# Pacing of the embedding-row gathers on the GpSimd queue

A Trainium2 kernel in raw Bass, reviewed for correctness before it was run.

## The reference

~~~python
import numpy as np
import jax
import jax.numpy as jnp
def _softmax(x, axis=-1):
    return jax.nn.softmax(x, axis=axis)
def _gelu(x):
    return jax.nn.gelu(x, approximate=True)
def _silu(x):
    return jax.nn.silu(x)
def _sigmoid(x):
    return jax.nn.sigmoid(x)
def _layernorm(x, axis=-1, eps=1e-05):
    m = jnp.mean(x, axis=axis, keepdims=True)
    v = jnp.var(x, axis=axis, keepdims=True)
    return (x - m) / jnp.sqrt(v + eps)
def _scatter_add(tgt, idx, src, axis=0):
    return tgt.at[idx].add(src)
def _segment_sum(src, seg, n):
    return jax.ops.segment_sum(src, seg, n)
kernel_name = 'mk_dlrm_tower_d1_rec_r8_b513ad'
def setup_inputs(seed: int=0):
    np.random.seed(seed)
    _w = jnp.asarray
    def _rec_inputs():
        import jax
        import jax.numpy as jnp
        _tk = jax.random.key(seed)
        dense_ctx = jax.random.normal(jax.random.fold_in(_tk, 190), (2048, 16), jnp.float32)
        ids = jnp.stack([jax.random.randint(jax.random.fold_in(_tk, 200 + f), (2048,), 0, v, jnp.int32) for f, v in enumerate([125000, 125000, 125000, 1000, 1000, 1250, 1250, 12500, 1250, 12500, 1250, 1250, 1250, 1250, 1000, 1000, 12500, 12500, 12500, 1000, 1250, 1250, 12500, 1250, 1250, 1000, 12500, 1250, 1250, 1000, 1000, 1000, 1000, 1000, 1250, 1250, 1000, 1000, 1250, 1000])], axis=1)
        tbl_0 = 0.05 * jax.random.normal(jax.random.fold_in(_tk, 500 + 0), (125000, 64), jnp.float32)
        tbl_1 = 0.05 * jax.random.normal(jax.random.fold_in(_tk, 500 + 1), (125000, 64), jnp.float32)
        tbl_2 = 0.05 * jax.random.normal(jax.random.fold_in(_tk, 500 + 2), (125000, 64), jnp.float32)
        tbl_3 = 0.05 * jax.random.normal(jax.random.fold_in(_tk, 500 + 3), (1000, 64), jnp.float32)
        tbl_4 = 0.05 * jax.random.normal(jax.random.fold_in(_tk, 500 + 4), (1000, 64), jnp.float32)
        tbl_5 = 0.05 * jax.random.normal(jax.random.fold_in(_tk, 500 + 5), (1250, 64), jnp.float32)
        tbl_6 = 0.05 * jax.random.normal(jax.random.fold_in(_tk, 500 + 6), (1250, 64), jnp.float32)
        tbl_7 = 0.05 * jax.random.normal(jax.random.fold_in(_tk, 500 + 7), (12500, 64), jnp.float32)
        tbl_8 = 0.05 * jax.random.normal(jax.random.fold_in(_tk, 500 + 8), (1250, 64), jnp.float32)
        tbl_9 = 0.05 * jax.random.normal(jax.random.fold_in(_tk, 500 + 9), (12500, 64), jnp.float32)
        tbl_10 = 0.05 * jax.random.normal(jax.random.fold_in(_tk, 500 + 10), (1250, 64), jnp.float32)
        tbl_11 = 0.05 * jax.random.normal(jax.random.fold_in(_tk, 500 + 11), (1250, 64), jnp.float32)
        tbl_12 = 0.05 * jax.random.normal(jax.random.fold_in(_tk, 500 + 12), (1250, 64), jnp.float32)
        tbl_13 = 0.05 * jax.random.normal(jax.random.fold_in(_tk, 500 + 13), (1250, 64), jnp.float32)
        tbl_14 = 0.05 * jax.random.normal(jax.random.fold_in(_tk, 500 + 14), (1000, 64), jnp.float32)
        tbl_15 = 0.05 * jax.random.normal(jax.random.fold_in(_tk, 500 + 15), (1000, 64), jnp.float32)
        tbl_16 = 0.05 * jax.random.normal(jax.random.fold_in(_tk, 500 + 16), (12500, 64), jnp.float32)
        tbl_17 = 0.05 * jax.random.normal(jax.random.fold_in(_tk, 500 + 17), (12500, 64), jnp.float32)
        tbl_18 = 0.05 * jax.random.normal(jax.random.fold_in(_tk, 500 + 18), (12500, 64), jnp.float32)
        tbl_19 = 0.05 * jax.random.normal(jax.random.fold_in(_tk, 500 + 19), (1000, 64), jnp.float32)
        tbl_20 = 0.05 * jax.random.normal(jax.random.fold_in(_tk, 500 + 20), (1250, 64), jnp.float32)
        tbl_21 = 0.05 * jax.random.normal(jax.random.fold_in(_tk, 500 + 21), (1250, 64), jnp.float32)
        tbl_22 = 0.05 * jax.random.normal(jax.random.fold_in(_tk, 500 + 22), (12500, 64), jnp.float32)
        tbl_23 = 0.05 * jax.random.normal(jax.random.fold_in(_tk, 500 + 23), (1250, 64), jnp.float32)
        tbl_24 = 0.05 * jax.random.normal(jax.random.fold_in(_tk, 500 + 24), (1250, 64), jnp.float32)
        tbl_25 = 0.05 * jax.random.normal(jax.random.fold_in(_tk, 500 + 25), (1000, 64), jnp.float32)
        tbl_26 = 0.05 * jax.random.normal(jax.random.fold_in(_tk, 500 + 26), (12500, 64), jnp.float32)
        tbl_27 = 0.05 * jax.random.normal(jax.random.fold_in(_tk, 500 + 27), (1250, 64), jnp.float32)
        tbl_28 = 0.05 * jax.random.normal(jax.random.fold_in(_tk, 500 + 28), (1250, 64), jnp.float32)
        tbl_29 = 0.05 * jax.random.normal(jax.random.fold_in(_tk, 500 + 29), (1000, 64), jnp.float32)
        tbl_30 = 0.05 * jax.random.normal(jax.random.fold_in(_tk, 500 + 30), (1000, 64), jnp.float32)
        tbl_31 = 0.05 * jax.random.normal(jax.random.fold_in(_tk, 500 + 31), (1000, 64), jnp.float32)
        tbl_32 = 0.05 * jax.random.normal(jax.random.fold_in(_tk, 500 + 32), (1000, 64), jnp.float32)
        tbl_33 = 0.05 * jax.random.normal(jax.random.fold_in(_tk, 500 + 33), (1000, 64), jnp.float32)
        tbl_34 = 0.05 * jax.random.normal(jax.random.fold_in(_tk, 500 + 34), (1250, 64), jnp.float32)
        tbl_35 = 0.05 * jax.random.normal(jax.random.fold_in(_tk, 500 + 35), (1250, 64), jnp.float32)
        tbl_36 = 0.05 * jax.random.normal(jax.random.fold_in(_tk, 500 + 36), (1000, 64), jnp.float32)
        tbl_37 = 0.05 * jax.random.normal(jax.random.fold_in(_tk, 500 + 37), (1000, 64), jnp.float32)
        tbl_38 = 0.05 * jax.random.normal(jax.random.fold_in(_tk, 500 + 38), (1250, 64), jnp.float32)
        tbl_39 = 0.05 * jax.random.normal(jax.random.fold_in(_tk, 500 + 39), (1000, 64), jnp.float32)
        _rk = jax.random.fold_in(_tk, 7)
        W_top1 = 0.0354441 * jax.random.normal(jax.random.fold_in(_tk, 801), (796, 512), jnp.float32)
        W_top2 = 0.0441942 * jax.random.normal(jax.random.fold_in(_tk, 802), (512, 256), jnp.float32)
        W_top3 = 0.0625 * jax.random.normal(jax.random.fold_in(_tk, 803), (256, 1), jnp.float32)
        b_top1 = jnp.zeros((512,), jnp.float32)
        b_top2 = jnp.zeros((256,), jnp.float32)
        return (dense_ctx, ids, tbl_0, tbl_1, tbl_2, tbl_3, tbl_4, tbl_5, tbl_6, tbl_7, tbl_8, tbl_9, tbl_10, tbl_11, tbl_12, tbl_13, tbl_14, tbl_15, tbl_16, tbl_17, tbl_18, tbl_19, tbl_20, tbl_21, tbl_22, tbl_23, tbl_24, tbl_25, tbl_26, tbl_27, tbl_28, tbl_29, tbl_30, tbl_31, tbl_32, tbl_33, tbl_34, tbl_35, tbl_36, tbl_37, tbl_38, tbl_39, W_top1, b_top1, W_top2, b_top2, W_top3)
    dense_ctx, ids, tbl_0, tbl_1, tbl_2, tbl_3, tbl_4, tbl_5, tbl_6, tbl_7, tbl_8, tbl_9, tbl_10, tbl_11, tbl_12, tbl_13, tbl_14, tbl_15, tbl_16, tbl_17, tbl_18, tbl_19, tbl_20, tbl_21, tbl_22, tbl_23, tbl_24, tbl_25, tbl_26, tbl_27, tbl_28, tbl_29, tbl_30, tbl_31, tbl_32, tbl_33, tbl_34, tbl_35, tbl_36, tbl_37, tbl_38, tbl_39, W_top1, b_top1, W_top2, b_top2, W_top3 = _rec_inputs()
    def _L0_rec_setup():
        import jax, jax.numpy as jnp
        import numpy as np
        B, N, E = (1024, 40, 64)
        P = N * (N - 1) // 2
        def _pair_indices(n):
            row, col = ([], [])
            for i in range(n - 1):
                for j in range(i + 1, n):
                    row.append(i)
                    col.append(j)
            return (np.asarray(row), np.asarray(col))
        key = jax.random.key(seed)
        k1, k2 = jax.random.split(key)
        inputs = jax.random.normal(k1, (B, N, E), dtype=jnp.float32)
        std = float(np.sqrt(2.0 / (E + E)))
        param = jax.random.normal(k2, (E, P, E), dtype=jnp.float32) * std
        return {'inputs': inputs, 'param': param}
    _L0_rec_all = _L0_rec_setup()
    _L0_rec_in = {k: v for k, v in _L0_rec_all.items() if k in ('param',)}
    del _L0_rec_all
    return {'dense_ctx': dense_ctx, 'ids': ids, 'tbl_0': tbl_0, 'tbl_1': tbl_1, 'tbl_2': tbl_2, 'tbl_3': tbl_3, 'tbl_4': tbl_4, 'tbl_5': tbl_5, 'tbl_6': tbl_6, 'tbl_7': tbl_7, 'tbl_8': tbl_8, 'tbl_9': tbl_9, 'tbl_10': tbl_10, 'tbl_11': tbl_11, 'tbl_12': tbl_12, 'tbl_13': tbl_13, 'tbl_14': tbl_14, 'tbl_15': tbl_15, 'tbl_16': tbl_16, 'tbl_17': tbl_17, 'tbl_18': tbl_18, 'tbl_19': tbl_19, 'tbl_20': tbl_20, 'tbl_21': tbl_21, 'tbl_22': tbl_22, 'tbl_23': tbl_23, 'tbl_24': tbl_24, 'tbl_25': tbl_25, 'tbl_26': tbl_26, 'tbl_27': tbl_27, 'tbl_28': tbl_28, 'tbl_29': tbl_29, 'tbl_30': tbl_30, 'tbl_31': tbl_31, 'tbl_32': tbl_32, 'tbl_33': tbl_33, 'tbl_34': tbl_34, 'tbl_35': tbl_35, 'tbl_36': tbl_36, 'tbl_37': tbl_37, 'tbl_38': tbl_38, 'tbl_39': tbl_39, 'W_top1': W_top1, 'b_top1': b_top1, 'W_top2': W_top2, 'b_top2': b_top2, 'W_top3': W_top3, 'L0_rec_param': _L0_rec_in['param']}
def reference(dense_ctx, ids, tbl_0, tbl_1, tbl_2, tbl_3, tbl_4, tbl_5, tbl_6, tbl_7, tbl_8, tbl_9, tbl_10, tbl_11, tbl_12, tbl_13, tbl_14, tbl_15, tbl_16, tbl_17, tbl_18, tbl_19, tbl_20, tbl_21, tbl_22, tbl_23, tbl_24, tbl_25, tbl_26, tbl_27, tbl_28, tbl_29, tbl_30, tbl_31, tbl_32, tbl_33, tbl_34, tbl_35, tbl_36, tbl_37, tbl_38, tbl_39, W_top1, b_top1, W_top2, b_top2, W_top3, L0_rec_param):
    import jax
    import jax.numpy as jnp
    def _L0_rec_ref(inputs, param):
        import jax, jax.numpy as jnp
        import numpy as np
        B, N, E = (1024, 40, 64)
        P = N * (N - 1) // 2
        def _pair_indices(n):
            row, col = ([], [])
            for i in range(n - 1):
                for j in range(i + 1, n):
                    row.append(i)
                    col.append(j)
            return (np.asarray(row), np.asarray(col))
        n = inputs.shape[1]
        rowidx, colidx = _pair_indices(n)
        p = inputs[:, rowidx]
        q = inputs[:, colidx]
        out = jnp.einsum('bie,fie,bif->bi', p, param, q)
        return out[:, None, :]
    e = jnp.stack([tbl_0[ids[:, 0]], tbl_1[ids[:, 1]], tbl_2[ids[:, 2]], tbl_3[ids[:, 3]], tbl_4[ids[:, 4]], tbl_5[ids[:, 5]], tbl_6[ids[:, 6]], tbl_7[ids[:, 7]], tbl_8[ids[:, 8]], tbl_9[ids[:, 9]], tbl_10[ids[:, 10]], tbl_11[ids[:, 11]], tbl_12[ids[:, 12]], tbl_13[ids[:, 13]], tbl_14[ids[:, 14]], tbl_15[ids[:, 15]], tbl_16[ids[:, 16]], tbl_17[ids[:, 17]], tbl_18[ids[:, 18]], tbl_19[ids[:, 19]], tbl_20[ids[:, 20]], tbl_21[ids[:, 21]], tbl_22[ids[:, 22]], tbl_23[ids[:, 23]], tbl_24[ids[:, 24]], tbl_25[ids[:, 25]], tbl_26[ids[:, 26]], tbl_27[ids[:, 27]], tbl_28[ids[:, 28]], tbl_29[ids[:, 29]], tbl_30[ids[:, 30]], tbl_31[ids[:, 31]], tbl_32[ids[:, 32]], tbl_33[ids[:, 33]], tbl_34[ids[:, 34]], tbl_35[ids[:, 35]], tbl_36[ids[:, 36]], tbl_37[ids[:, 37]], tbl_38[ids[:, 38]], tbl_39[ids[:, 39]]], axis=1)
    z = _L0_rec_ref(e, L0_rec_param)
    z = z.reshape(z.shape[0], -1)
    h = jnp.concatenate([z, dense_ctx], axis=1)
    h = jnp.maximum(h @ W_top1 + b_top1, 0.0)
    h = jnp.maximum(h @ W_top2 + b_top2, 0.0)
    y = h @ W_top3
    return y
_drawn_inputs = setup_inputs
def setup_inputs(seed=0):
    import zlib
    import numpy as np
    out = dict(_drawn_inputs(seed))
    spreads = {'b_top1': (0.0, 0.1), 'b_top2': (0.0, 0.1)}
    factors = {}
    for name, (base, spread) in spreads.items():
        noise = np.random.default_rng([zlib.crc32(name.encode()), seed]).standard_normal(out[name].shape)
        drawn = base * np.exp(spread * noise) if base else spread * noise
        out[name] = jnp.asarray(drawn.astype(out[name].dtype))
    for name, factor in factors.items():
        out[name] = (out[name] * factor).astype(out[name].dtype)
    return out
~~~

## The kernel before

This version passed the check below.

~~~python
from contextlib import ExitStack
import concourse.bass as bass
from concourse import mybir
F32 = mybir.dt.float32
I32 = mybir.dt.int32
ALU = mybir.AluOpType
ACT = mybir.ActivationFunctionType
AX = mybir.AxisListType
P = 128
E = 64
FIELDS = 40
BATCH = 2048
DENSE = 16
H1, H2 = 512, 256
TILES = FIELDS // 2
NB = 512
CHUNKS = BATCH // NB
BT = NB // P
FIXED = 4
UNITS = [(m, k) for m in range(TILES) for k in range(FIXED if m >= FIXED else 0, m + m % 2)]
NU = len(UNITS)
BLOCKS = [(u, jj) for u, (m, k) in enumerate(UNITS) for jj in ((0, 1) if k < m else (0,))]
NBLK = len(BLOCKS)
BLOCKS_OF = [[b for b, (v, _) in enumerate(BLOCKS) if v == u] for u in range(NU)]
WIDES = [(m, t) for m in range(FIXED, TILES) for t in range(BT)]
NW = len(WIDES)
WIDE_PAIRS = 4 * FIXED
ALL_TILES = CHUNKS * TILES
IDX = FIELDS * BT
PIECE = 12
W_SLOTS = 3
G_SLOTS = 6
RING = 7
PROD_SLOTS = 12
WIDE_SLOTS = 4
REDUCE_LAG = 4
COLS = 4
SUMS = 2 * COLS
GROUPS = -(-NBLK // SUMS)
GROUP_FIRST = [min(SUMS * g, NBLK) for g in range(GROUPS + 1)]
Z_FIRST = [0, 7, 13, 19, 25, GROUPS]
ZS = len(Z_FIRST) - 1
HALVES = WIDE_PAIRS * (TILES - FIXED) // P
ZT = ZS + HALVES
Z_SLOTS = ZT + 3
DENSE_TILE = 3
DENSE_AT = (24, 56)
DENSE_PART = 8
ONE_HOT = (4, 5, 6, 7)
SMALL = (3, 4, 14, 15, 19, 25, 29, 30)
OTHERS = [f for f in range(FIELDS) if f not in SMALL]
FIELD_AT = OTHERS[:2 * ONE_HOT[0]] + list(SMALL) + OTHERS[2 * ONE_HOT[0]:]
HOT_P, HOT_J, HOT_SPLIT = 125, 8, 112
HOT_AT = {0: (4, 5, 6), 2: (7,)}
FIRST_TILES = [4, 5, 6, 7, 0, 1, 2, 3]
KH1, KH2 = H1 // P, H2 // P
STEPS = KH1 + KH2 + 1
TILE_AT = [-23, -14, -14, -1, -1, 8, 8, 8, 20, 20, 29, 37, 56, 66, 75, 75, 112, 112, 150, 171]
STEP_AT = [33, 50, 90, 103, 126, 137, 165]
TURN_LAG = 14
GROUP_LAG = [8, 7, 6, 5, 7, 5, 3, 6, 5, 5, 5, 6, 6, 6, 5, 5, 4, 4, 4, 5, 4, 5, 4, 5, 4, 5, 5, 5, 4, 4, 4, 3, 5]
BEHIND_LAST = 8
def pair(i, j):
    return i * FIELDS - i * (i + 1) // 2 + j - i - 1
def order(c):
    units = [("unit", u) for u in range(NU)]
    wides = [("wide", v) for v in range(NW)]
    head = sum(m < FIXED for m, _ in UNITS)
    if c > 0:
        items = units[:head]
        spread = NU - head - BEHIND_LAST
        for v in range(NW - 1):
            items += [wides[v]] + units[head + spread * v // (NW - 1):head + spread * (v + 1) // (NW - 1)]
        return items + [wides[-1]] + units[head + spread:]
    hot = [item for item in units if UNITS[item[1]][0] in ONE_HOT]
    items = hot + units[:head]
    for m in range(FIXED, TILES):
        row = [item for item in units if UNITS[item[1]][0] == m and item not in hot]
        for t in range(BT):
            items += [wides[(m - FIXED) * BT + t]] + row[len(row) * t // BT:len(row) * (t + 1) // BT]
    return items
ORDERS = [order(c) for c in range(CHUNKS)]
ITEMS = [(c, kind, i) for c in range(CHUNKS) for kind, i in ORDERS[c]]
NI = NU + NW
ALL_ITEMS = len(ITEMS)
PLACE = {item: n for n, item in enumerate(ITEMS)}
def row_of(item):
    _, kind, i = item
    return UNITS[i][0] if kind == "unit" else WIDES[i][0]
FIRST_OF = {}
for _n, _item in enumerate(ITEMS):
    FIRST_OF.setdefault((_item[0], row_of(_item)), _n)
def weight_plan():
    columns, place, pieces, at = [], {}, [], {}
    for c in range(CHUNKS):
        first = True
        for kind, i in ORDERS[c]:
            if kind == "wide" and WIDES[i][1] > 0:
                place[c, kind, i] = place[c, kind, i - 1]
                pieces[place[c, kind, i][0]][2] = PLACE[c, kind, i]
                continue
            size = 1 if kind == "unit" else FIXED
            if first or pieces[-1][1] + size > PIECE:
                if first and c > 1:
                    start = NU + FIXED * (TILES - FIXED)
                else:
                    start = len(columns)
                if not first and c > 1:
                    start = pieces[-1][0] + pieces[-1][1]
                pieces.append([start, 0, 0])
                first = False
            piece = pieces[-1]
            place[c, kind, i] = len(pieces) - 1, piece[1]
            if c < 2:
                m = row_of((c, kind, i))
                columns += [(m, UNITS[i][1])] if kind == "unit" else [(m, k) for k in range(FIXED)]
            piece[1] += size
            piece[2] = max(piece[2], PLACE[c, kind, i])
    return columns, place, pieces
COLUMNS, WEIGHT_PLACE, PIECES = weight_plan()
MLP_BEHIND = 2 * W_SLOTS
IDX_BEHIND = {c: 2 + W_SLOTS + min(WEIGHT_PLACE[c - 1, kind, i][0] for kind, i in ORDERS[c - 1]) for c in range(2, CHUNKS)}
def through(n):
    return 2 * (n + 1)
def unit_place(c, u):
    first = [v for v in range(NU) if UNITS[v][0] in ONE_HOT] if c == 0 else []
    return first.index(u) if u in first else u + sum(v > u for v in first)
UNIT_ORDER = [sorted(range(NU), key=lambda u: unit_place(c, u)) for c in range(CHUNKS)]
UNIT_PLACE = [[UNIT_ORDER[c].index(u) for u in range(NU)] for c in range(CHUNKS)]
BLOCK_ORDER = [[b for u in UNIT_ORDER[c] for b in BLOCKS_OF[u]] for c in range(CHUNKS)]
def z_tile_of(g):
    return max(t for t in range(ZS) if Z_FIRST[t] <= g)
def group_of(b):
    return max(g for g in range(GROUPS) if GROUP_FIRST[g] <= b)
def z_row(b):
    t = z_tile_of(group_of(b))
    v = b - GROUP_FIRST[Z_FIRST[t]]
    return t, 32 * (v % COLS) + 2 * (v // COLS)
def pairs_of(b):
    u, jj = BLOCKS[b]
    m, k = UNITS[u]
    if k < m:
        return [(2 * k + f, 2 * m + jj) for f in range(2)]
    return [(2 * m - 2, 2 * m - 1), (2 * m, 2 * m + 1)]
def prep_at(tile):
    c, m = divmod(tile, TILES)
    if c == 0:
        first = FIRST_OF[0, 5 if m == 4 else max(m, 1)]
        return first if m <= ONE_HOT[-1] else first - m
    return c * NI + TILE_AT[m]
def group_at(group):
    c, g = divmod(group, GROUPS)
    return last_of_group(group) + GROUP_LAG[g]
def last_of_group(group):
    c, g = divmod(group, GROUPS)
    return PLACE[c, "unit", BLOCKS[BLOCK_ORDER[c][GROUP_FIRST[g + 1] - 1]][0]]
def groups_with(c, place):
    return c * GROUPS + group_of(BLOCK_ORDER[c].index(BLOCKS_OF[UNIT_ORDER[c][place]][-1])) + 1
def turn_at(half):
    c, h = divmod(half, HALVES)
    return PLACE[c, "wide", NW // HALVES * (h + 1) - 1] + TURN_LAG
def reduced_by_vector(c, v):
    m, t = WIDES[v]
    return c == 0 and (t == 3 and m < 12 or t == 1 and m < 8)
def fixed_slot(c):
    return c % 2 * FIXED
def slot_of(tile):
    c, m = divmod(tile, TILES)
    if m < FIXED:
        return fixed_slot(c) + m, c // 2 + 1
    n = c * (TILES - FIXED) + m - FIXED - len(ONE_HOT)
    return 2 * FIXED + n % G_SLOTS, n // G_SLOTS + 1
def last_reader(c, m):
    return max(PLACE[c, kind, i] for kind, i in ORDERS[c]
               if (m in UNITS[i] or UNITS[i] == (m + 1, m + 1) if kind == "unit" else m == WIDES[i][0]))
TILE_ORDER = FIRST_TILES + list(range(len(FIRST_TILES), ALL_TILES))
T_NUMBER = {tile: n for n, tile in enumerate(TILE_ORDER)}
GATHERED = [tile for tile in range(ALL_TILES) if tile not in ONE_HOT]
TILES_AT = {}
for _t in TILE_ORDER:
    TILES_AT.setdefault(prep_at(_t), []).append(_t)
STEPS_AT = {(_c + 1) * NI + STEP_AT[_s]: (_c, _s) for _c in range(CHUNKS - 1) for _s in range(STEPS)}
HALVES_ALL = CHUNKS * HALVES
TURNS_AT = {turn_at(_h): _h for _h in range(HALVES_ALL)}
Z_ORDER = [item for _, item in sorted(
    [(group_at(c * GROUPS + Z_FIRST[t + 1] - 1) + 0.5, (c, t)) for c in range(CHUNKS) for t in range(ZS)]
    + [(turn_at(h), (h // HALVES, ZS + h % HALVES)) for h in range(HALVES_ALL)])]
Z_NUMBER = {item: n for n, item in enumerate(Z_ORDER)}
def z_all(c):
    return max(Z_NUMBER[c, t] for t in range(ZT)) + 1
def bank_plan():
    takers = []
    for n in range(ALL_ITEMS):
        takers += [("tile", t) for t in TILES_AT.get(n, ())]
        if n in STEPS_AT:
            c, s = STEPS_AT[n]
            takers.append(("step", c * STEPS + s))
        if n in TURNS_AT:
            takers.append(("turn", TURNS_AT[n]))
        takers += [("item", n)] * 2
    takers.append(("step", (CHUNKS - 1) * STEPS))
    takers += [("turn", h) for h in range(HALVES_ALL) if turn_at(h) >= ALL_ITEMS]
    takers += [("step", (CHUNKS - 1) * STEPS + s) for s in range(1, STEPS)]
    banks, before, owner = {}, {}, [None] * RING
    for i, taker in enumerate(takers):
        banks.setdefault(taker, []).append(i % RING)
        before.setdefault(taker, []).append(owner[i % RING])
        owner[i % RING] = taker
    return banks, before
BANKS, BEFORE = bank_plan()
def tiles_of(item):
    c, kind, i = item
    if kind == "wide":
        return [*range(FIXED), WIDES[i][0]]
    m, k = UNITS[i]
    return [m, k] if k < m else [m, m - 1]
def tile_waits():
    waits, most = {}, 0
    for n, item in enumerate(ITEMS):
        need = max(T_NUMBER[item[0] * TILES + m] for m in tiles_of(item)) + 1
        if need > most:
            waits[n] = most = need
    return waits
TILE_WAITS = tile_waits()
def bilinear_tower(nc, tables, idx, hot_ids, dense_t, weights, w1z, b1c, w2p, b2c, w3c, out):
    with ExitStack() as ctx:
        def sb(name, shape, dt=F32):
            return ctx.enter_context(nc.sbuf_tensor(name, shape, dt))
        def ps(name, shape):
            return ctx.enter_context(nc.psum_tensor(name, shape, F32))
        def sem(name):
            return ctx.enter_context(nc.semaphore(name))
        idx_now = sb("idx_now", [P, 2, IDX], I32)
        rows = sb("rows", [P, 2 * FIXED + G_SLOTS, BT, 2 * E])
        e_t = sb("e_t", [P, TILES, NB])
        w = sb("w", [P, W_SLOTS, PIECE * P])
        prod = sb("prod", [P, PROD_SLOTS, 2, NB])
        wide_prod = sb("wide_prod", [P, WIDE_SLOTS, 2, NB])
        z_b = sb("z_b", [P, HALVES, BT, P])
        z_t = sb("z_t", [P, Z_SLOTS, NB])
        w1 = sb("w1", [P, ZT * H1])
        w2 = sb("w2", [P, KH1, H2])
        w3 = sb("w3", [P, KH2])
        b1 = sb("b1", [P, KH1])
        b2 = sb("b2", [P, KH2])
        h1 = sb("h1", [P, KH1, NB])
        h2 = sb("h2", [P, KH2, NB])
        ident = sb("ident", [P, P])
        strip = sb("strip", [P, 62])
        first_row = sb("first_row", [P, 1], I32)
        first_row_f = sb("first_row_f", [P, 1])
        y = h1[0:1, 0, :]
        hot_table = [z_t[0:HOT_P, q, :] for q in range(len(SMALL))]
        hot_idx = [(h1[:, q, :] if q < KH1 else h2[:, q - KH1, :] if q < KH1 + KH2
                    else z_t[:, q + len(SMALL) - KH1 - KH2, :]).bitcast(I32) for q in range(len(SMALL))]
        hot = [wide_prod[0:HOT_P, q // 2, q % 2, :] for q in range(2 * WIDE_SLOTS)]
        ring = ps("ring", [P, RING, NB])
        z_ps = ps("z_ps", [P, NB])
        consts = sem("consts")
        strip_written = sem("strip_written")
        idx_in = sem("idx_in")
        mlp_in = sem("mlp_in")
        gathered = [sem(f"gathered{i}") for i in range(2 * FIXED + G_SLOTS)]
        w_in = [sem(f"w_in{i}") for i in range(W_SLOTS)]
        dense_in = sem("dense_in")
        hot_in = [sem(f"hot_in{i}") for i in range(len(ONE_HOT))]
        hot_ready = sem("hot_ready")
        hot_used = sem("hot_used")
        rows_known = sem("rows_known")
        transposed = sem("transposed")
        e_ready = sem("e_ready")
        t_ready = sem("t_ready")
        t_free = sem("t_free")
        summed = sem("summed")
        reduced_s = sem("reduced_s")
        reduced_v = sem("reduced_v")
        turned = sem("turned")
        z_copied = sem("z_copied")
        step_ps = sem("step_ps")
        step_done = sem("step_done")
        y_out = sem("y_out")
        block = ctx.enter_context(nc.Block())
        def wait_reduced(engine, wides):
            by_vector = sum(reduced_by_vector(*divmod(v, NW)) for v in range(wides))
            if by_vector:
                engine.wait_ge(reduced_v, by_vector)
            if wides > by_vector:
                engine.wait_ge(reduced_s, wides - by_vector)
        @block.sync
        def _(sp):
            def load(piece):
                slot = piece % W_SLOTS
                start, n, _ = PIECES[piece]
                sp.dma_start(w[:, slot, :n * P], weights[:, start * P:(start + n) * P]).then_inc(w_in[slot], 16)
            def load_idx(c):
                sp.dma_start(idx_now[:, c % 2, :], idx[:, c * IDX:c * IDX + IDX]).then_inc(idx_in, 16)
            def load_tables(i):
                for h in range(2):
                    table = tables[2 * ONE_HOT[i] + h].rearrange("(p j) e -> p (j e)", j=HOT_J)
                    for part in (slice(0, HOT_SPLIT), slice(HOT_SPLIT, HOT_P)):
                        sp.dma_start(z_t[part, 2 * i + h, :], table[part, :]).then_inc(hot_in[i], 16)
            load_idx(0)
            for i in range(2):
                load_tables(i)
            load(0)
            for i in range(2, len(ONE_HOT)):
                load_tables(i)
            sp.wait_ge(transposed, T_NUMBER[0] + 1)
            load_idx(1)
            for piece in range(1, W_SLOTS):
                load(piece)
            for piece in range(W_SLOTS, len(PIECES)):
                sp.wait_ge(t_ready, through(PIECES[piece - W_SLOTS][2]))
                load(piece)
                if piece == MLP_BEHIND:
                    for dst, src in ((b1[:, :], b1c), (b2[:, :], b2c), (w3[:, :], w3c), (w2[:, :, :], w2p),
                                     (w1[:, :], w1z)):
                        sp.dma_start(dst, src).then_inc(mlp_in, 16)
                for c in range(2, CHUNKS):
                    if piece == IDX_BEHIND[c]:
                        sp.wait_ge(transposed, (c - 1) * TILES)
                        load_idx(c)
        @block.gpsimd
        def _(pool):
            nc.gpsimd.memset(ident[:, :], 0.0).then_inc(consts, 1)
            pool.wait_ge(consts, 1)
            nc.gpsimd.affine_select(out=ident[:, :], in_=ident[:, :], compare_op=ALU.not_equal, fill=1.0,
                                    base=0, pattern=[[-1, P]], channel_multiplier=1).then_inc(consts, 1)
            nc.gpsimd.iota(first_row[:, :], [[1, 1]], base=0, channel_multiplier=HOT_J).then_inc(rows_known, 1)
            pool.wait_ge(idx_in, 16)
            for tile in GATHERED:
                c, m = divmod(tile, TILES)
                slot, use = slot_of(tile)
                if c > 0 and m == 0:
                    pool.wait_ge(idx_in, 16 * (c + 1))
                if m < FIXED and use > 1:
                    pool.wait_ge(t_free, through(PLACE[c - 2, "wide", NW - 1]))
                elif use > 1:
                    last = max(t for t in GATHERED if t < tile and slot_of(t)[0] == slot)
                    pool.wait_ge(transposed, T_NUMBER[last] + 1)
                for f in range(2):
                    for t in range(BT):
                        col = (m * 2 + f) * BT + t
                        nc.gpsimd.indirect_dma_start(
                            out=rows[:, slot, t, E * f:E * f + E], out_offset=None, in_=tables[m * 2 + f],
                            in_offset=bass.IndirectOffsetOnAxis(ap=idx_now[:, c % 2, col:col + 1], axis=0),
                        ).then_inc(gathered[slot], 16)
                    if c > 0 or m > 0 or f > 0:
                        pool.wait_ge(gathered[slot], 16 * BT * (f + 1 + 2 * (use - 1)))
        @block.scalar
        def _(act):
            for i in range(len(ONE_HOT)):
                for h in range(2):
                    q = 2 * i + h
                    act.dma_start(hot_idx[q], hot_ids[q:q + 1, :].broadcast_to([P, NB])).then_inc(hot_in[i], 16)
            def prepare(tile):
                c, m = divmod(tile, TILES)
                act.wait_ge(transposed, T_NUMBER[tile] + 1)
                if c > 0:
                    act.wait_ge(t_free, through(last_reader(c - 1, m)))
                nc.scalar.activation(e_t[:, m, :], ring[:, BANKS["tile", tile][0], :], ACT.Copy).then_inc(e_ready, 1)
            def z_slot(c, t):
                number = Z_NUMBER[c, t]
                if number >= Z_SLOTS:
                    act.wait_ge(step_ps, Z_ORDER[number - Z_SLOTS][0] * STEPS + KH1)
                return number % Z_SLOTS
            def copy_z(c, t):
                slot = z_slot(c, t)
                act.wait_ge(summed, c * GROUPS + Z_FIRST[t + 1])
                nc.scalar.activation(z_t[:, slot, :], z_ps[:, :], ACT.Copy).then_inc(z_copied, 1)
                if t == DENSE_TILE:
                    act.wait_ge(z_copied, Z_NUMBER[c, t] + 1)
                    for part, row in enumerate(DENSE_AT):
                        act.dma_start(z_t[row:row + DENSE_PART, slot, :],
                                      dense_t[DENSE_PART * part:DENSE_PART * part + DENSE_PART,
                                              c * NB:c * NB + NB]).then_inc(dense_in, 16)
            def copy_half(half):
                c, h = divmod(half, HALVES)
                slot = z_slot(c, ZS + h)
                act.wait_ge(turned, half + 1)
                nc.scalar.activation(z_t[:, slot, :], ring[:, BANKS["turn", half][0], :],
                                     ACT.Copy).then_inc(z_copied, 1)
            def reduce(c, v):
                m, t = WIDES[v]
                h, first = divmod((m - FIXED) * WIDE_PAIRS, P)
                slot = (c * NW + v) % WIDE_SLOTS
                if v % (NW // HALVES) == 0 and c > 0:
                    act.wait_ge(turned, (c - 1) * HALVES + h + 1)
                act.wait_ge(t_free, through(PLACE[c, "wide", v]))
                for jj in range(2):
                    for i in range(2 * FIXED):
                        products = wide_prod[:, slot, jj, E * i:E * i + E]
                        col = first + 2 * FIXED * jj + i
                        last = nc.scalar.activation(products, products, ACT.Copy, accum_out=z_b[:, h, t, col:col + 1])
                last.then_inc(reduced_s, 1)
            def finish_step(c, s):
                src = ring[:, BANKS["step", c * STEPS + s][0], :]
                act.wait_ge(step_ps, c * STEPS + s + 1)
                if s < KH1:
                    if s == 0 and c > 0:
                        act.wait_ge(y_out, 16 * c)
                    nc.scalar.activation(h1[:, s, :], src, ACT.Relu, bias=b1[:, s:s + 1]).then_inc(step_done, 1)
                elif s < KH1 + KH2:
                    h = s - KH1
                    nc.scalar.activation(h2[:, h, :], src, ACT.Relu, bias=b2[:, h:h + 1]).then_inc(step_done, 1)
                else:
                    nc.scalar.activation(y, src[0:1, :], ACT.Copy).then_inc(step_done, 1)
                    act.wait_ge(step_done, (c + 1) * STEPS)
                    act.dma_start(out[:, c * NB:c * NB + NB], y).then_inc(y_out, 16)
            for n in range(ALL_ITEMS + max(GROUP_LAG) + 1):
                for tile in TILES_AT.get(n, ()):
                    prepare(tile)
                if n == NI:
                    act.wait_ge(mlp_in, 5 * 16)
                if n in STEPS_AT:
                    finish_step(*STEPS_AT[n])
                if n in TURNS_AT and n < ALL_ITEMS:
                    copy_half(TURNS_AT[n])
                for c, t in Z_ORDER:
                    if t < ZS and group_at(c * GROUPS + Z_FIRST[t + 1] - 1) == n:
                        copy_z(c, t)
                done = n - REDUCE_LAG
                if 0 <= done < ALL_ITEMS and ITEMS[done][1] == "wide":
                    c, _, v = ITEMS[done]
                    if not reduced_by_vector(c, v):
                        reduce(c, v)
            for half in range(HALVES_ALL):
                if turn_at(half) >= ALL_ITEMS:
                    copy_half(half)
            c = CHUNKS - 1
            for s in range(STEPS):
                finish_step(c, s)
            act.wait_ge(y_out, 16 * CHUNKS)
        @block.vector
        def _(dve):
            nc.vector.memset(strip[:, :], 0.0).then_inc(strip_written, 1)
            dve.wait_ge(strip_written, 1)
            nc.vector.memset(strip[0:E, 30:31], 1.0).then_inc(strip_written, 1)
            nc.vector.memset(strip[E:P, 31:32], 1.0).then_inc(strip_written, 1)
            def unit(n, c, u):
                m, k = UNITS[u]
                number = c * NU + UNIT_PLACE[c][u]
                if number >= PROD_SLOTS:
                    dve.wait_ge(summed, groups_with(*divmod(number - PROD_SLOTS, NU)))
                dst, banks = prod[:, number % PROD_SLOTS, :, :], BANKS["item", n]
                for j, bank in enumerate(banks):
                    dve.wait_ge(t_ready, 2 * n + j + 1)
                    if k == m:
                        half = slice(E * j, E * j + E)
                        nc.vector.tensor_tensor(dst[half, 0, :], ring[half, bank, :], e_t[half, m - 1 + j, :],
                                                ALU.mult).then_inc(t_free, 1)
                    else:
                        nc.vector.tensor_tensor(dst[:, j, :], ring[:, bank, :], e_t[:, k, :],
                                                ALU.mult).then_inc(t_free, 1)
            def wide(n, c, v):
                m, t = WIDES[v]
                number = c * NW + v
                if number >= WIDE_SLOTS:
                    wait_reduced(dve, number - WIDE_SLOTS + 1)
                dst = wide_prod[:, number % WIDE_SLOTS, :, :].rearrange("p j (k f) -> p j k f", k=FIXED)
                src = ring[:, :, :].rearrange("p b (k f) -> p b k f", k=FIXED)
                for j, bank in enumerate(BANKS["item", n]):
                    dve.wait_ge(t_ready, 2 * n + j + 1)
                    nc.vector.tensor_tensor(dst[:, j, :, :], src[:, bank, :, :],
                                            rows[:, fixed_slot(c):fixed_slot(c) + FIXED, t, :],
                                            ALU.mult).then_inc(t_free, 1)
            def reduce(n, c, v):
                m, t = WIDES[v]
                h, first = divmod((m - FIXED) * WIDE_PAIRS, P)
                if v % (NW // HALVES) < BT and c > 0:
                    dve.wait_ge(turned, (c - 1) * HALVES + h + 1)
                dve.wait_ge(t_free, through(n))
                nc.vector.tensor_reduce(z_b[:, h, t, first:first + WIDE_PAIRS],
                                        wide_prod[:, (c * NW + v) % WIDE_SLOTS, :, :].rearrange(
                                            "p j (i f) -> p (j i) f", f=E), AX.X, ALU.add).then_inc(reduced_v, 1)
            def one_hot(tile):
                i = ONE_HOT.index(tile)
                dve.wait_ge(hot_in[i], 6 * 16)
                for j in range(HOT_J):
                    for h in range(2):
                        number = (i * HOT_J + j) * 2 + h
                        if number >= len(hot):
                            before = number - len(hot)
                            if before % (2 * HOT_J) == 2 * HOT_J - 1:
                                dve.wait_ge(transposed, T_NUMBER[ONE_HOT[before // (2 * HOT_J)]] + 1)
                            else:
                                dve.wait_ge(hot_used, before + 1 - before // (2 * HOT_J))
                        nc.vector.tensor_scalar(hot[number % len(hot)], hot_idx[2 * i + h][0:HOT_P, :], first_row_f[0:HOT_P, :],
                                                float(j), ALU.subtract, ALU.is_equal).then_inc(hot_ready, 1)
            dve.wait_ge(rows_known, 1)
            nc.vector.tensor_copy(first_row_f[:, :], first_row[:, :]).then_inc(rows_known, 1)
            dve.wait_ge(rows_known, 2)
            for n, (c, kind, i) in enumerate(ITEMS):
                for tile in HOT_AT.get(n, ()):
                    one_hot(tile)
                if kind == "unit":
                    unit(n, c, i)
                else:
                    wide(n, c, i)
                if n > 0 and ITEMS[n - 1][1] == "wide" and reduced_by_vector(ITEMS[n - 1][0], ITEMS[n - 1][2]):
                    reduce(n - 1, ITEMS[n - 1][0], ITEMS[n - 1][2])
        @block.tensor
        def _(pe):
            pe.wait_ge(consts, 2)
            pe.wait_ge(strip_written, 3)
            def take_bank(taker, i=0):
                before, bank = BEFORE[taker][i], BANKS[taker][i]
                if before is not None:
                    kind, n = before
                    if kind == "turn":
                        pe.wait_ge(z_copied, Z_NUMBER[n // HALVES, ZS + n % HALVES] + 1)
                    elif kind == "item":
                        pe.wait_ge(t_free, 2 * n + BANKS[before].index(bank) + 1)
                    else:
                        pe.wait_ge(*{"tile": (e_ready, T_NUMBER.get(n, 0) + 1), "step": (step_done, n + 1)}[kind])
                return ring[:, bank, :]
            def look_up_tile(tile):
                i = ONE_HOT.index(tile)
                dst = take_bank(("tile", tile))
                pe.wait_ge(hot_in[i], 6 * 16)
                for j in range(HOT_J):
                    for h in range(2):
                        number = (i * HOT_J + j) * 2 + h
                        pe.wait_ge(hot_ready, number + 1)
                        last = nc.tensor.matmul(dst[E * h:E * h + E, :], hot_table[2 * i + h][:, E * j:E * j + E],
                                                hot[number % len(hot)], start=j == 0, stop=j == HOT_J - 1)
                        if (j, h) != (HOT_J - 1, 1):
                            last.then_inc(hot_used, 1)
                last.then_inc(transposed, 1)
            def transpose_tile(tile):
                slot, use = slot_of(tile)
                pe.wait_ge(gathered[slot], use * 2 * BT * 16)
                dst = take_bank(("tile", tile))
                for t in range(BT):
                    last = nc.tensor.transpose(dst[:, P * t:P * t + P], rows[:, slot, t, :], ident[:, :])
                last.then_inc(transposed, 1)
            def turn_half(half):
                wait_reduced(pe, (half + 1) * (NW // HALVES))
                dst = take_bank(("turn", half))
                for t in range(BT):
                    last = nc.tensor.transpose(dst[:, P * t:P * t + P], z_b[:, half % HALVES, t, :], ident[:, :])
                last.then_inc(turned, 1)
            def bilinear(n, c, kind, i):
                m = row_of((c, kind, i))
                if n in TILE_WAITS:
                    pe.wait_ge(e_ready, TILE_WAITS[n])
                piece, o = WEIGHT_PLACE[c, kind, i]
                slot = piece % W_SLOTS
                if o == 0:
                    pe.wait_ge(w_in[slot], 16 * (piece // W_SLOTS + 1))
                diagonal = kind == "unit" and UNITS[i][1] == m
                for b, jj in enumerate((1, 0) if diagonal else (0, 1)):
                    field = slice(E * jj, E * jj + E)
                    dst = take_bank(("item", n), b)
                    if kind == "unit":
                        nc.tensor.matmul(dst, w[field, slot, P * o:P * o + P],
                                         e_t[field, m - 1 if diagonal and b == 0 else m, :],
                                         start=True, stop=True).then_inc(t_ready, 1)
                    else:
                        t = WIDES[i][1]
                        nc.tensor.matmul(dst, e_t[field, m, P * t:P * t + P],
                                         w[field, slot, P * o:P * o + FIXED * P],
                                         start=True, stop=True).then_inc(t_ready, 1)
            def sum_group(group):
                c, g = divmod(group, GROUPS)
                t = z_tile_of(g)
                if g == Z_FIRST[t] and group > 0:
                    before = (c, t - 1) if t > 0 else (c - 1, ZS - 1)
                    pe.wait_ge(z_copied, Z_NUMBER[before] + 1)
                pe.wait_ge(t_free, through(last_of_group(group)))
                first, end = GROUP_FIRST[Z_FIRST[t]], GROUP_FIRST[Z_FIRST[t + 1]]
                for i in range(GROUP_FIRST[g], GROUP_FIRST[g + 1]):
                    b = BLOCK_ORDER[c][i]
                    u, jj = BLOCKS[b]
                    col, r = (b - first) % COLS, (b - first) // COLS
                    last = nc.tensor.matmul(z_ps[32 * col:32 * col + 32, :], strip[:, 30 - 2 * r:62 - 2 * r],
                                            prod[:, (c * NU + UNIT_PLACE[c][u]) % PROD_SLOTS, jj, :],
                                            start=i < first + COLS, stop=i + COLS >= end)
                last.then_inc(summed, 1)
            def layer1(c, h, t, dst, start, stop):
                return nc.tensor.matmul(dst, w1[:, t * H1 + P * h:t * H1 + P * h + P],
                                        z_t[:, Z_NUMBER[c, t] % Z_SLOTS, :], start=start, stop=stop)
            def layer2(h, k, dst):
                return nc.tensor.matmul(dst, w2[:, k, P * h:P * h + P], h1[:, k, :], start=k == 0, stop=k == KH1 - 1)
            def layer3(k, dst):
                return nc.tensor.matmul(dst, w3[:, k:k + 1], h2[:, k, :], start=k == 0, stop=k == KH2 - 1)
            def tower_step(c, s):
                dst = take_bank(("step", c * STEPS + s))
                if s < KH1:
                    if s == 0:
                        pe.wait_ge(mlp_in, 5 * 16)
                        pe.wait_ge(z_copied, z_all(c))
                        pe.wait_ge(dense_in, (c + 1) * 32)
                    for t in range(ZT):
                        last = layer1(c, s, t, dst, t == 0, t == ZT - 1)
                elif s < KH1 + KH2:
                    pe.wait_ge(step_done, c * STEPS + KH1)
                    for k in range(KH1):
                        last = layer2(s - KH1, k, dst)
                else:
                    pe.wait_ge(step_done, c * STEPS + KH1 + KH2)
                    for k in range(KH2):
                        last = layer3(k, dst[0:1, :])
                last.then_inc(step_ps, 1)
            group = 0
            for n, (c, kind, i) in enumerate(ITEMS):
                for tile in TILES_AT.get(n, ()):
                    if tile in ONE_HOT:
                        look_up_tile(tile)
                    else:
                        transpose_tile(tile)
                if n in STEPS_AT:
                    tower_step(*STEPS_AT[n])
                if n in TURNS_AT:
                    turn_half(TURNS_AT[n])
                bilinear(n, c, kind, i)
                while group < CHUNKS * GROUPS and group_at(group) <= n:
                    sum_group(group)
                    group += 1
            c = CHUNKS - 1
            early = sorted(range(ZT), key=lambda t: Z_NUMBER[c, t])
            late = [t for t in early if t == ZS - 1 or t >= ZS and turn_at(c * HALVES + t - ZS) >= ALL_ITEMS]
            early = [t for t in early if t not in late]
            first = take_bank(("step", c * STEPS))
            pe.wait_ge(z_copied, max(Z_NUMBER[c, t] for t in early) + 1)
            pe.wait_ge(dense_in, (c + 1) * 32)
            for t in early:
                layer1(c, 0, t, first, t == early[0], False)
            while group < CHUNKS * GROUPS:
                sum_group(group)
                group += 1
            for half in range(HALVES_ALL):
                if turn_at(half) >= ALL_ITEMS:
                    turn_half(half)
            banks = [first] + [take_bank(("step", c * STEPS + s)) for s in range(1, KH1)]
            for s in range(1, KH1):
                for t in early:
                    layer1(c, s, t, banks[s], t == early[0], False)
            pe.wait_ge(z_copied, z_all(c))
            for s in range(KH1):
                for t in late:
                    last = layer1(c, s, t, banks[s], False, t == late[-1])
                last.then_inc(step_ps, 1)
            banks = [take_bank(("step", c * STEPS + s)) for s in range(KH1, STEPS)]
            for k in range(KH1):
                pe.wait_ge(step_done, c * STEPS + k + 1)
                for h in range(KH2):
                    last = layer2(h, k, banks[h])
                    if k == KH1 - 1:
                        last.then_inc(step_ps, 1)
            for k in range(KH2):
                pe.wait_ge(step_done, c * STEPS + KH1 + k + 1)
                last = layer3(k, banks[KH2][0:1, :])
            last.then_inc(step_ps, 1)
def kernel(**inputs):
    import numpy as np
    import concourse.bacc as bacc
    from concourse.bass_utils import run_bass_kernel_spmd
    tables = [np.ascontiguousarray(inputs[f"tbl_{f}"]) for f in FIELD_AT]
    ids = np.asarray(inputs["ids"])[:, FIELD_AT]
    hot_ids = np.ascontiguousarray(ids[:NB, 2 * ONE_HOT[0]:2 * ONE_HOT[-1] + 2].T)
    ids = ids.reshape(CHUNKS, BT, P, FIELDS)
    idx = np.ascontiguousarray(ids.transpose(2, 0, 3, 1).reshape(P, CHUNKS * IDX))
    param = np.asarray(inputs["L0_rec_param"])
    def matrix(p, q):
        p, q = FIELD_AT[p], FIELD_AT[q]
        return param[:, pair(q, p)] if q < p else param[:, pair(p, q)].T
    def pair_at(p, q):
        return pair(*sorted((FIELD_AT[p], FIELD_AT[q])))
    weights = np.zeros((P, len(COLUMNS), 2, E), param.dtype)
    for n, (m, k) in enumerate(COLUMNS):
        if k < m:
            for jj in range(2):
                for f in range(2):
                    weights[E * jj:E * jj + E, n, f] = matrix(2 * m + jj, 2 * k + f)
        else:
            weights[E:P, n, 0] = matrix(2 * m - 1, 2 * m - 2)
            weights[:E, n, 1] = matrix(2 * m, 2 * m + 1)
    weights = weights.reshape(P, len(COLUMNS) * P)
    w_top1 = np.asarray(inputs["W_top1"])
    w1z = np.zeros((ZT, P, H1), w_top1.dtype)
    for b in range(NBLK):
        t, r = z_row(b)
        for f, (i, j) in enumerate(pairs_of(b)):
            w1z[t, r + f] = w_top1[pair_at(i, j)]
    for m in range(FIXED, TILES):
        for jj in range(2):
            for i in range(2 * FIXED):
                h, r = divmod((m - FIXED) * WIDE_PAIRS + 2 * FIXED * jj + i, P)
                w1z[ZS + h, r] = w_top1[pair_at(i, 2 * m + jj)]
    w_dense = w_top1[FIELDS * (FIELDS - 1) // 2:]
    for part, row in enumerate(DENSE_AT):
        w1z[DENSE_TILE, row:row + DENSE_PART] = w_dense[DENSE_PART * part:DENSE_PART * part + DENSE_PART]
    arrays = {
        "idx": idx,
        "hot_ids": hot_ids,
        "dense_t": np.ascontiguousarray(np.asarray(inputs["dense_ctx"]).T),
        "weights": weights,
        "w1z": np.ascontiguousarray(w1z.transpose(1, 0, 2).reshape(P, ZT * H1)),
        "b1c": np.ascontiguousarray(np.asarray(inputs["b_top1"]).reshape(H1 // P, P).T),
        "w2p": np.ascontiguousarray(np.asarray(inputs["W_top2"]).reshape(H1 // P, P, H2).transpose(1, 0, 2)),
        "b2c": np.ascontiguousarray(np.asarray(inputs["b_top2"]).reshape(H2 // P, P).T),
        "w3c": np.ascontiguousarray(np.asarray(inputs["W_top3"]).reshape(H2 // P, P).T),
    }
    nc = bacc.Bacc("TRN2", target_bir_lowering=False, num_devices=1)
    def dram(name, a):
        return nc.dram_tensor(name, a.shape, mybir.dt.from_np(a.dtype), kind="ExternalInput").ap()
    table_aps = [dram(f"tbl_{f}", a) for f, a in enumerate(tables)]
    aps = {name: dram(name, a) for name, a in arrays.items()}
    out = nc.dram_tensor("y_out_dram", (1, BATCH), F32, kind="ExternalOutput").ap()
    bilinear_tower(nc, table_aps, aps["idx"], aps["hot_ids"], aps["dense_t"], aps["weights"], aps["w1z"], aps["b1c"],
                   aps["w2p"], aps["b2c"], aps["w3c"], out)
    arrays.update({f"tbl_{f}": a for f, a in enumerate(tables)})
    r = run_bass_kernel_spmd(nc, [arrays], core_ids=[0])
    return r.results[0]["y_out_dram"].reshape(BATCH, 1)
~~~

## The change

The GpSimd queue used to stop after each field's four gathers until their rows had landed, so each field paid a full DMA round trip. The change drops that wait and spaces the gathers with a short `memset` of a scratch tile `pad` after each one. Gathers may then run ahead as far as the row slots allow. TensorE's existing wait on `gathered[slot]` still guards every use of the rows.

~~~diff
--- before.py
+++ after.py
@@ -246,8 +246,9 @@
         h1 = sb("h1", [P, KH1, NB])
         h2 = sb("h2", [P, KH2, NB])
         ident = sb("ident", [P, P])
         strip = sb("strip", [P, 62])
+        pad = sb("pad", [P, P])
         first_row = sb("first_row", [P, 1], I32)
         first_row_f = sb("first_row_f", [P, 1])
         y = h1[0:1, 0, :]
         hot_table = [z_t[0:HOT_P, q, :] for q in range(len(SMALL))]
@@ -344,10 +345,9 @@
                         nc.gpsimd.indirect_dma_start(
                             out=rows[:, slot, t, E * f:E * f + E], out_offset=None, in_=tables[m * 2 + f],
                             in_offset=bass.IndirectOffsetOnAxis(ap=idx_now[:, c % 2, col:col + 1], axis=0),
                         ).then_inc(gathered[slot], 16)
-                    if c > 0 or m > 0 or f > 0:
-                        pool.wait_ge(gathered[slot], 16 * BT * (f + 1 + 2 * (use - 1)))
+                        nc.gpsimd.memset(pad[:, :], 0.0)
         @block.scalar
         def _(act):
             for i in range(len(ONE_HOT)):
                 for h in range(2):
~~~

## The check

The check is the build for the chip, then a run in the instruction-level simulator with its race detector on. The run must end, and the outputs must be finite and agree with the reference within bounds. The ways it can end:

A. it passes
B. a data race: two accesses to the same memory (SBUF, PSUM or DRAM) that nothing orders, a PSUM bank conflict among them
C. a semaphore race: a wait that different increments can meet, or an increment or clear that is not ordered with a wait and can change what the wait sees
D. deadlock or hang: instructions wait on each other for ever, whether the build finds the cycle, the simulator stops, or the run times out
E. NaN or inf turns up in an output or on the way
F. wrong values: finite, but they differ from the reference by more than the check allows
G. a read of memory that was never written or still holds another tile's data, or an access out of bounds
H. the build refuses the kernel: no space, an operand or instruction that the hardware rules do not allow, or a check of the builder such as low-precision accumulation
I. the chip stops the program with an error

## The review, before the run

**Arrival of the rows.** The removed line was GpSimd's own wait. The consumer's guard remains: `pe.wait_ge(gathered[slot], use * 2 * BT * 16)`, which is 128 per use. Each use issues 2 fields × 4 gathers × 16 = 128. PE asks only for the full total, so eight gathers sharing one semaphore leave no ambiguous intermediate value. Tile 0 already had all eight in flight before the change. Safe.

**Reuse of row slots.**
- For the six rotating slots, GpSimd still waits `transposed >= T_NUMBER[last] + 1`. PE reaches that count only after its gathered wait and its reads of the slot.
- For the fixed slots, GpSimd waits `t_free` through the last wide item of chunk c-2. That also covers VectorE's reads of `rows`.
- Increments for use+1 therefore cannot precede PE's wait for use. No semaphore race found.

**VectorE reading `rows` in `wide`.** It is ordered by `t_ready`, then `TILE_WAITS` on `e_ready`, then `transposed`, then `gathered`. Safe.

**`idx_now`.** Two halves alternate. `load_idx(2)` waits for 20 transposes and `load_idx(3)` for 40. By then every gather of the chunk that used that half has finished. The third load lies behind chunk 1's items, so it cannot satisfy GpSimd's wait for `idx_in` 32 early. Safe.

**Depth of the DMA queue.** In chunk 0, tiles 0–3 and 8–13 go out with no slot wait. That is 10 tiles × 8 = 80 gathers of 128 rows of 256 bytes. Spread evenly over 16 engines at 8 rows plus one completion descriptor, it is about 720 descriptors per engine if nothing drained. They drain while later ones are generated. This is a small risk.

**Deadlock.** A wait was removed and none added, and the order of the remaining waits is unchanged.

**Space.** Per partition, the old tensors come to about 210,976 bytes: `prod` 49,152, `e_t` 40,960, `rows` 28,672, `z_t` 20,480, `w` 18,432, `wide_prod` 16,384, `w1` 14,336 and the rest. `pad` adds 512, giving about 211,488. The Trainium skill's "SBUF — State Buffer" page leaves about 208 KiB, or 212,992 bytes. It fits, with little to spare.

**`pad`, the least trustworthy place.** `nc.gpsimd.memset(pad[:, :], 0.0)` runs after every gather. Gathered tiles number 80 - 4 = 76, so there are 76 × 8 = 608 writes of the same 128 × 512 bytes.
- None carries a `then_inc`, and no `wait_ge` refers to an earlier memset's completion. Within a field, four run with only gather issues between them.
- The remaining waits on `idx_in`, `transposed` and `t_free` say nothing about a memset, because the gather's increments come from the DMA.
- The values are identical and nobody reads them, so the output cannot change. A detector compares accesses rather than values.

The Trainium skill's "GPSIMD Engine Reference" says that consecutive Pool instructions are not a barrier between Q7 cores and that completion gates whatever waits on the instruction's semaphore. Its measured hazard is a read across cores. Two memsets over the same partitions use the same cores, so silicon would probably land them in order.

The kernel's own habit points the other way. VectorE's first `strip` memset has `.then_inc(strip_written, 1)` and `dve.wait_ge(strip_written, 1)` before the overlapping memsets. That is exactly a same-engine write after write. `ident` likewise has `pool.wait_ge(consts, 1)`. Outside TensorE, no overlapping pair of same-engine writes in the passing version was found without an ordering chain. If program order alone does not count as ordering, the second memset is reported at the first field.

**Numerics.** Unchanged.

Closing it would take a semaphore on the memset with a wait before the next, or disjoint destinations.

A 35%, B 51%, C 3%, D 4%, E 0%, F 1%, G 1%, H 4%, I 1%.

Forecast: B

## The result

The version failed with a data race.

~~~text
RaceCondition: Single-core race (core 0)
WRITE(pad) without proper synchronization with prior op WRITE(pad) which is Pool instruction #10, but this WRITE is only synchronized with Pool instructions through #5.
Prior Instruction I-225 :  PL Memset out=[dt.float32@pad_set:[[128, 128], [1, 128]]] mode=Const constant=0 
Current Instruction I-229 :  PL Memset out=[dt.float32@pad_set:[[128, 128], [1, 128]]] mode=Const constant=0 
~~~

## The repair

A later version passed the same check. Against the failing version:

~~~diff
--- before.py
+++ after.py
@@ -265,6 +265,7 @@
         w_in = [sem(f"w_in{i}") for i in range(W_SLOTS)]
         dense_in = sem("dense_in")
         hot_in = [sem(f"hot_in{i}") for i in range(len(ONE_HOT))]
+        paced = sem("paced")
         hot_ready = sem("hot_ready")
         hot_used = sem("hot_used")
         rows_known = sem("rows_known")
@@ -329,6 +330,7 @@
                                     base=0, pattern=[[-1, P]], channel_multiplier=1).then_inc(consts, 1)
             nc.gpsimd.iota(first_row[:, :], [[1, 1]], base=0, channel_multiplier=HOT_J).then_inc(rows_known, 1)
             pool.wait_ge(idx_in, 16)
+            paused = 0
             for tile in GATHERED:
                 c, m = divmod(tile, TILES)
                 slot, use = slot_of(tile)
@@ -346,7 +348,10 @@
                             out=rows[:, slot, t, E * f:E * f + E], out_offset=None, in_=tables[m * 2 + f],
                             in_offset=bass.IndirectOffsetOnAxis(ap=idx_now[:, c % 2, col:col + 1], axis=0),
                         ).then_inc(gathered[slot], 16)
-                        nc.gpsimd.memset(pad[:, :], 0.0)
+                        if paused > 0:
+                            pool.wait_ge(paced, paused)
+                        nc.gpsimd.memset(pad[:, :], 0.0).then_inc(paced, 1)
+                        paused += 1
         @block.scalar
         def _(act):
             for i in range(len(ONE_HOT)):
~~~

## Which parts matter

Each of these was run through the same check:

- only the part of the repair at lines 268 to 268 (from `hot_ready = sem("hot_ready")`) of the failing version: failed with a data race, as before
- only the part of the repair at lines 332 to 332 (from `for tile in GATHERED:`) of the failing version: failed with a data race, as before
- the repair without its part at lines 349 to 349 (from `nc.gpsimd.memset(pad[:, :], 0.0)`) of the failing version: failed with a data race, as before

## Why

The fault is the line the change adds after every gather:

`nc.gpsimd.memset(pad[:, :], 0.0)`

There is one `pad`, of 128 partitions by 128 fp32 columns, and every trip writes the whole of it. `GATHERED` holds 80 - 4 = 76 tiles. Each tile runs 2 × 4 = 8 trips of the inner loop, so 608 memsets hit the same bytes. The message shows this region for both sides: `pad_set:[[128, 128], [1, 128]]`.

No `pad` memset carries a `then_inc`, so no wait can learn that one has finished. The waits GpSimd still performs are on `consts`, `idx_in`, `t_free` and `transposed`. None of these is raised by a `pad` memset. `gathered[slot]` is raised by the DMA, and GpSimd no longer waits on it.

The detector did not accept program order on Pool as ordering for these two writes. It found a second write of `pad` whose known progress of Pool ended at an earlier instruction: "only synchronized with Pool instructions through #5", while the prior memset is "Pool instruction #10". That is a write-after-write race on `pad`, with Pool on both sides.

The repair has three parts.
- `paced = sem("paced")` makes a semaphore. Alone it failed as before, since nothing uses it.
- `paused = 0` starts a counter. Alone it also failed as before.
- The third part replaces the memset line. It adds `pool.wait_ge(paced, paused)` before the memset and `.then_inc(paced, 1)` on it, then counts. The repair without this part failed as before, so this part is necessary.

By reading, the third part cannot stand alone, because it names `paced` and `paused`. Its inner lines were not tried apart. The wait and the increment need each other by reading; each alone is not run. The test `if paused > 0:` only skips a wait for zero; dropping it is not run.

With the repair, a memset that follows k others waits for `paced` to reach k. Only those k can raise it, since the next memset stands behind the wait. The wait therefore has one meaning, and each write comes after the completion of the one before it. This is a real ordering, so it cures the race and does more than quiet the check.

The deleted lines, `if c > 0 or m > 0 or f > 0:` and the `pool.wait_ge(gathered[slot], ...)` under it, are not the cause. The repaired version passes without them. The extra space for `pad` is not the cause either, since the passing version keeps it.

The evidence leaves some things open. The tool's numbering of Pool instructions is not explained, so #5 and #10 are not tied here to particular lines. Whether the memset, with or without its wait, usefully spaces the gathers is not shown. Deleting `pad` and its memset would remove this race by reading, but that is not run.

## On a chip

Probably only the checker objects to these writes. The Trainium skill's page "GPSIMD Engine Reference" says each Q7 core serves its own 16 partitions of every Pool instruction and finishes its share before starting the next, and in the code every memset covers the same partitions with the same 0.0 and nothing reads `pad`. This is inferred from that page and the code; no chip run is shown.

## The review in hindsight

The forecast was right and the cause was named exactly. The deciding step was to look past the harmless values ("A detector compares accesses rather than values") and ask what reports a memset's completion. The review found that none carries a `then_inc` and that the gather's increments come from the DMA.

It then used the kernel's own habit as evidence: the first `strip` memset increments `strip_written` and is waited for before the overlapping ones, although both are on VectorE. That is the same pattern of two overlapping writes on one engine.

It left 35% on a pass because it could not tell whether program order would count as ordering. The result settles that for two Pool memsets. Among its other closed points, the space for `pad`, the reuse of row slots and the removed wait are borne out in this check by the repaired version, which keeps these three and passes.

## What to carry to other kernels

When a change adds an instruction outside TensorE only for its duration, treat its scratch output as a real buffer: there, repeated writes of the same bytes need an order to pass this check even if nobody reads them and the value never changes. Two Pool writes in program order were reported as a race by this check; an increment on each write and a wait before the next one cleared it. A DMA's semaphore reports that DMA's completion, not that of a memset issued beside it, so look for an increment on the instruction whose completion is in question, or on a later compute instruction of the same engine.
